# A change to a kernel

A Trainium2 kernel in raw Bass. Each change is traced through the code before it is run; then its result is given, and at the end why.

## The inputs

The reference program's inputs, by name, type and shape:

~~~text
L0_attn_a_hidden_states: float32 [2, 512, 256]
L0_attn_a_x_proj_w: float32 [48, 256]
L0_attn_a_dt_proj_w: float32 [256, 16]
L0_attn_a_dt_proj_b: float32 [256]
L0_attn_a_A_log: float32 [256, 16]
L0_attn_a_D: float32 [256]
L0_attn_b_gamma: float32 [256]
L0_attn_b_Wq: float32 [256, 2048]
L0_attn_b_Wkv: float32 [256, 256]
L0_attn_b_Wo: float32 [2048, 256]
L0_ffn_gate_w: float32 [16, 256]
L0_ffn_Wg: float32 [16, 256, 128]
L0_ffn_Wu: float32 [16, 256, 128]
L0_ffn_Wd: float32 [16, 128, 256]
L0_ffn_sWg: float32 [256, 256]
L0_ffn_sWu: float32 [256, 256]
L0_ffn_sWd: float32 [256, 256]
L1_attn_a_Wq: float32 [2048, 256]
L1_attn_a_Wk: float32 [512, 256]
L1_attn_a_Wv: float32 [512, 256]
L1_attn_a_Wo: float32 [256, 2048]
L1_attn_b_wq: float32 [256, 2048]
L1_attn_b_wk: float32 [256, 2048]
L1_attn_b_wv: float32 [256, 2048]
L1_attn_b_wo: float32 [2048, 256]
L1_ffn_gate_w: float32 [64, 256]
L1_ffn_w_gate: float32 [64, 256, 176]
L1_ffn_w_up: float32 [64, 256, 176]
L1_ffn_w_down: float32 [64, 176, 256]
L1_ffn_sw_gate: float32 [256, 352]
L1_ffn_sw_up: float32 [256, 352]
L1_ffn_sw_down: float32 [352, 256]
~~~

## The kernel

This version passes the check below. Parts that the changes do not touch are left out, as marked.

~~~python
from contextlib import ExitStack
import concourse.bass as bass
from concourse import mybir
F32 = mybir.dt.float32
BF16 = mybir.dt.bfloat16
F32R = mybir.dt.float32r
ALU = mybir.AluOpType
ACT = mybir.ActivationFunctionType
AX = mybir.AxisListType
P = 128
T, H = 1024, 256
SEQ = 512
NSEQ = T // SEQ
NT, NC = T // P, H // P
EPS = 1e-5
HEADS = 16
N_STATE, DT_RANK = 16, 16
XROWS = 3 * 2 * N_STATE + DT_RANK
# ... lines 19 to 24 left out
GE = P // CAP
# ... lines 26 to 28 left out
class Count:
    def __init__(self, nc, name, prime=0):
        self.sem = nc.alloc_semaphore(f"{name}_{nc.next_id()}")
        self.prime = prime
def sbuf(nc, name, shape, dtype):
    return nc.sbuf_tensor(f"{name}_{nc.next_id()}", shape, dtype)
def psum(nc, name, shape, dtype):
    return nc.psum_tensor(f"{name}_{nc.next_id()}", shape, dtype)
def wait(eng, count, n, i=0, per=0):
    if isinstance(i, int):
        n += i * per
        if n > 0:
            eng.wait_ge(count.sem, n + count.prime)
    else:
        assert n + count.prime > 0, (count.sem, n)
        eng.wait_ge(count.sem, i * per + (n + count.prime))
# ... lines 45 to 47 left out
class Norm:
    def __init__(self, nc, g, turn, gamma=None, again=False, split=False):
        self.g, self.turn, self.gamma, self.split = g, turn, gamma, split
        self.rounds = 2 if again else 1
        self.stats, self.moments, self.rooted, self.over, self.normed, self.turned = (
            Count(nc, n) for n in ("stats", "moments", "rooted", "over", "normed", "turned"))
        self.kept = [Count(nc, "kept_first"), Count(nc, "kept_second")]
        self.high, self.low = Count(nc, "high"), Count(nc, "low")
        self.counts = [self.stats, self.moments, self.rooted, self.over, self.normed, self.turned,
                       *self.kept, self.high, self.low]
    def wait_xt(self, eng):
        for s in range(NSEQ):
            eng.wait_ge(self.kept[s].sem, NC)
    def wait_parts(self, eng, s=NSEQ - 1):
        eng.wait_ge(self.low.sem, NC * (s + 1))
    def wait_xn(self, eng):
        eng.wait_ge(self.normed.sem, NT * self.rounds)
    def vector(self, dve):
        g, half = self.g, NT // 2
        for r in range(self.rounds):
            src = g.xn if r else g.x
            for h in range(2):
                if r:
                    dve.wait_ge(self.normed.sem, NT + half * (h - 1))
                for t in range(h * half, (h + 1) * half):
                    dve.bn_stats(g.bn[:, t, :], src[:, t, :]).then_inc(self.stats.sem, 1)
                for t in range(h * half, (h + 1) * half):
                    dve.wait_ge(self.stats.sem, NT * r + t + 1)
                    dve.bn_aggr(g.mv[:, t, :], g.bn[:, t, :]).then_inc(self.moments.sem, 1)
            for h in range(2):
                cut = slice(h * half, (h + 1) * half)
                dve.wait_ge(self.rooted.sem, 2 * r + h + 1)
                dve.reciprocal(g.rstd[:, cut], g.std[:, cut]).then_inc(self.over.sem, 1)
                dve.wait_ge(self.over.sem, 2 * r + h + 1)
                dve.wait_ge(self.moments.sem, NT * r + (h + 1) * half)
                for t in range(h * half, (h + 1) * half):
                    dve.tensor_scalar(g.xn[:, t, :], src[:, t, :], g.mv[:, t, 0:1], g.rstd[:, t:t + 1],
                                      ALU.subtract, ALU.mult).then_inc(self.normed.sem, 1)
        for j in range(NC):
            if self.split:
                self.part_low(dve, 0, j)
            self.keep(dve, 1, j)
        for j in range(NC if self.split else 0):
            self.part_low(dve, 1, j)
    def part_low(self, dve, s, c):
        g, cut = self.g, slice(s * SEQ, (s + 1) * SEQ)
        dve.wait_ge(self.high.sem, s * NC + c + 1)
        dve.tensor_tensor(g.xl[:, c, cut], g.xt[:, c, cut], g.xh[:, c, cut].bitcast(F32), ALU.subtract) \
            .then_inc(self.low.sem, 1)
    def keep(self, eng, s, c):
        src, dst = self.turn[:, c, s * SEQ:(s + 1) * SEQ], self.g.xt[:, c, s * SEQ:(s + 1) * SEQ]
        gamma = None if self.gamma is None else self.gamma[:, c:c + 1]
        eng.wait_ge(self.turned.sem, (s * NC + c + 1) * (NT // 2))
        if s == 0:
            op = eng.activation(dst, src, ACT.Copy) if gamma is None else \
                eng.activation(dst, src, ACT.Copy, scale=gamma)
        else:
            op = eng.tensor_copy(dst, src) if gamma is None else eng.tensor_scalar(dst, src, gamma, None, ALU.mult)
        op.then_inc(self.kept[s].sem, 1)
    def roots(self, act):
        g, half = self.g, NT // 2
        for r in range(self.rounds):
            for h in range(2):
                cut = slice(h * half, (h + 1) * half)
                act.wait_ge(self.moments.sem, NT * r + (h + 1) * half)
                if r:
                    act.wait_ge(self.over.sem, h + 1)
                act.activation(g.std[:, cut], g.mv[:, cut, 1], ACT.Sqrt, bias=g.eps[:, 0:1]) \
                    .then_inc(self.rooted.sem, 1)
    def keeps(self, act):
        g = self.g
        for s in range(NSEQ):
            for c in range(NC):
                if s == 0:
                    self.keep(act, 0, c)
                if self.split:
                    act.wait_ge(self.kept[s].sem, c + 1)
                    cut = slice(s * SEQ, (s + 1) * SEQ)
                    act.activation(g.xh[:, c, cut], g.xt[:, c, cut], ACT.Copy).then_inc(self.high.sem, 1)
    def tensor(self, pe):
        g, half = self.g, NT // 2
        for s in range(NSEQ):
            for c in range(NC):
                for t in range(s * half, (s + 1) * half):
                    pe.wait_ge(self.normed.sem, NT * (self.rounds - 1) + t + 1)
# ... lines 133 to 169 stand in the diff
            sp.dma_start(dtw[:, :], d["dtw"]).then_inc(c["loaded"].sem, 16)
            sp.dma_start(vecs[:, :], d["vecs"]).then_inc(c["loaded"].sem, 16)
            sp.dma_start(pick1[:, :], d["pick"]).then_inc(c["loaded"].sem, 16)
# ... lines 173 to 193 stand in the diff
            norm.wait_xt(pe)
# ... lines 195 to 286 stand in the diff
            norm.wait_xt(dve)
# ... lines 288 to 296 stand in the diff
            link(dve.tensor_tensor(rest[:, :], rows[0:A3, :], part[:, :], ALU.subtract))
            link(dve.tensor_copy(part[:, :], rest[:, :]))
# ... lines 299 to 345 stand in the diff
def mixture(nc, g, d):
    c = {n: Count(nc, n, p) for n, p in (
        ("loaded", 0), ("gu_even", 0), ("gu_odd", 0), ("d_even", 0), ("d_odd", 0), ("logits", 0), ("gates", 0),
        ("own", 0), ("gu_high", 2), ("gu_low", 2), ("d_high", 2), ("d_low", 2),
        ("inner", 4), ("silu", 4), ("prod", 4), ("high", 4), ("low", 4), ("down", 4), ("added", 4))}
    gu_full, d_full = (c["gu_even"], c["gu_odd"]), (c["d_even"], c["d_odd"])
    GU = 2 * NC * FF0
    LAST = NU0 // 2 - 1
    with (
        sbuf(nc, "router", [P, NC, NE0], F32) as router,
        sbuf(nc, "gu", [P, 2, GU], F32) as gu,
        sbuf(nc, "gu_hi", [P, 2, GU], F32R) as gu_hi,
        sbuf(nc, "gu_lo", [P, 2, GU], F32R) as gu_lo,
        sbuf(nc, "wd", [P, 2, H], F32) as wd,
        sbuf(nc, "wd_hi", [P, 2, H], F32R) as wd_hi,
        sbuf(nc, "wd_lo", [P, 2, H], F32R) as wd_lo,
        sbuf(nc, "score", [P, NT, NE0], F32) as score,
        sbuf(nc, "left", [P, NT, NE0], F32) as left,
        sbuf(nc, "top", [P, NT, 8], F32) as top,
        sbuf(nc, "total", [P, NT], F32) as total,
        sbuf(nc, "weight", [P, NT, NU0], F32) as weight,
        sbuf(nc, "silu", [P, NSEQ, SEQ], F32) as silu,
        sbuf(nc, "inner", [P, NSEQ, SEQ], F32) as inner,
        sbuf(nc, "inner_hi", [P, 2, T], F32R) as inner_hi,
        sbuf(nc, "inner_lo", [P, 2, T], F32R) as inner_lo,
        psum(nc, "gate", [P, NSEQ, SEQ], F32) as gate,
        psum(nc, "up", [P, NSEQ, SEQ], F32) as up,
        psum(nc, "outs", [P, NT, H], F32) as outs,
        nc.Block() as block,
    ):
        norm = Norm(nc, g, outs[:, :, :].rearrange("p (c a) h -> p c (a h)", c=NC), split=True)
        @block.sync
        def _(sp):
            sp.dma_start(router[:, :, :], d["router0"]).then_inc(c["loaded"].sem, 16)
            with sp.Fori(0, NU0 // 2) as i:
                for k in range(2):
                    src = d["w0"][bass.ds(2 * i + k, 1)].rearrange("o p n -> p (o n)")
                    wait(sp, c["gu_low"], k - 1, i, 2)
                    sp.dma_start(gu[:, k, :], src[:, 0:GU]).then_inc(gu_full[k].sem, 16)
                    wait(sp, c["d_low"], k - 1, i, 2)
                    sp.dma_start(wd[:, k, :], src[:, GU:]).then_inc(d_full[k].sem, 16)
        @block.tensor
        def _(pe):
            pe.sem_inc(c["down"].sem, c["down"].prime)
            pe.sem_inc(c["inner"].sem, c["inner"].prime)
            norm.tensor(pe)
            pe.wait_ge(c["loaded"].sem, 16)
            norm.wait_xt(pe)
            for t in range(NT):
                for kc in range(NC):
                    last = pe.matmul(outs[:, 0, t * NE0:(t + 1) * NE0], g.xt[:, kc, t * P:(t + 1) * P],
                                     router[:, kc, :], start=(kc == 0), stop=(kc == NC - 1))
            last.then_inc(c["logits"].sem, 1)
            def gate_up(i, n):
                k = n % 2
                wait(pe, c["gu_low"], n + 1, i, 2)
                for s in range(NSEQ):
                    if isinstance(i, int) and i == n == 0:
                        norm.wait_parts(pe, s)
                    wait(pe, c["prod"], 2 * n - 1 + s, i, 4)
                    cut = slice(s * SEQ, (s + 1) * SEQ)
                    for which, to in enumerate((gate, up)):
                        for kc in range(NC):
                            col = slice((which * NC + kc) * FF0, (which * NC + kc + 1) * FF0)
                            pe.matmul(to[:, s, :], gu_hi[:, k, col], g.xh[:, kc, cut], start=(kc == 0), stop=False)
                            pe.matmul(to[:, s, :], gu_hi[:, k, col], g.xl[:, kc, cut], start=False, stop=False)
                            last = pe.matmul(to[:, s, :], gu_lo[:, k, col], g.xh[:, kc, cut],
                                             start=False, stop=(kc == NC - 1))
                    last.then_inc(c["inner"].sem, 1)
            def down(i, n):
                k = n % 2
                wait(pe, c["d_low"], n + 1, i, 2)
                for t in range(NT):
                    if t % 4 == 0:
                        wait(pe, c["low"], 2 * n + t // 4 + 1, i, 4)
                    if t % 2 == 0:
                        wait(pe, c["added"], 4 * n - 3 + t // 2, i, 8)
                    cut = slice(t * P, (t + 1) * P)
# ... lines 424 to 430 left out
            with pe.Fori(0, LAST) as i:
# ... lines 432 to 434 left out
            gate_up(LAST, 1)
            down(LAST, 0)
            down(LAST, 1)
        @block.scalar
        def _(act):
            for n in ("silu", "high", "gu_high", "d_high"):
                act.sem_inc(c[n].sem, c[n].prime)
            def split_gu(i, n):
                wait(act, gu_full[n % 2], 16 * (n // 2) + 16, i, 16)
                wait(act, c["inner"], 2 * n - 2, i, 4)
                act.activation(gu_hi[:, n % 2, :], gu[:, n % 2, :], ACT.Copy).then_inc(c["gu_high"].sem, 1)
            def split_d(i, n):
                wait(act, d_full[n % 2], 16 * (n // 2) + 16, i, 16)
                wait(act, c["down"], 2 * n - 2, i, 4)
                act.activation(wd_hi[:, n % 2, :], wd[:, n % 2, :], ACT.Copy).then_inc(c["d_high"].sem, 1)
            def inner_values(i, n):
                for s in range(NSEQ):
                    wait(act, c["inner"], 2 * n + s + 1, i, 4)
                    wait(act, c["prod"], 2 * n - 1 + s, i, 4)
                    act.activation(silu[:, s, :], gate[:, s, :], ACT.Silu).then_inc(c["silu"].sem, 1)
                for s in range(NSEQ):
                    wait(act, c["prod"], 2 * n + s + 1, i, 4)
                    wait(act, c["down"], 2 * n - 3 + s, i, 4)
                    act.activation(inner_hi[:, n % 2, s * SEQ:(s + 1) * SEQ], inner[:, s, :], ACT.Copy) \
# ... lines 459 to 468 left out
            with act.Fori(0, LAST) as i:
# ... lines 470 to 473 left out
            split_d(LAST, 1)
            inner_values(LAST, 1)
        @block.gpsimd
        def _(pool):
            pool.sem_inc(c["gu_low"].sem, c["gu_low"].prime)
            pool.sem_inc(c["d_low"].sem, c["d_low"].prime)
# ... lines 480 to 490 left out
            with pool.Fori(0, LAST) as i:
# ... lines 492 to 494 left out
            split_d(LAST, 1)
        @block.vector
        def _(dve):
            for n in ("prod", "low", "added"):
                dve.sem_inc(c[n].sem, c[n].prime)
            norm.vector(dve)
            def inner_values(i, n):
                for s in range(NSEQ):
                    wait(dve, c["silu"], 2 * n + s + 1, i, 4)
                    wait(dve, c["low"], 2 * n - 1 + s, i, 4)
                    dve.tensor_tensor(inner[:, s, :], silu[:, s, :], up[:, s, :], ALU.mult) \
                        .then_inc(c["prod"].sem, 1)
            def inner_low(i, n, s):
                wait(dve, c["high"], 2 * n + s + 1, i, 4)
                cut = slice(s * SEQ, (s + 1) * SEQ)
                dve.tensor_tensor(inner_lo[:, n % 2, cut], inner[:, s, :], inner_hi[:, n % 2, cut].bitcast(F32),
                                  ALU.subtract).then_inc(c["low"].sem, 1)
            def add(i, n, half):
                for t in range(4 * half, 4 * half + 4):
                    if t % 4 == 0:
                        wait(dve, c["down"], 2 * n + t // 4 + 1, i, 4)
                    if t % 2 == 0:
                        wait(dve, c["added"], 4 * n - 3 + t // 2, i, 8)
                    e = bass.ds(2 * i + n, 1)
                    last = dve.scalar_tensor_tensor(g.x[:, t, :], outs[:, t, :], weight[:, t, e],
                                                    g.x[:, t, :], ALU.mult, ALU.add)
                    if t % 2 == 1:
                        last.then_inc(c["added"].sem, 1)
            own = [0]
            def link(op):
                own[0] += 1
                op.then_inc(c["own"].sem, 1)
                dve.wait_ge(c["own"].sem, own[0])
            dve.memset(weight[:, :, NE0:], 1.0)
            dve.wait_ge(c["gates"].sem, 1)
            for t in range(NT):
                op = dve.max(top[:, t, :], score[:, t, :])
                if t == NT - 1:
                    link(op)
            for t in range(NT):
                op = dve.match_replace(left[:, t, :], top[:, t, :], score[:, t, :], -1.0)
                if t == NT - 1:
                    link(op)
            link(dve.scalar_tensor_tensor(left[:, :, :], left[:, :, :], 0.0, score[:, :, :], ALU.is_lt, ALU.mult))
            link(dve.reduce_sum(total[:, :], left[:, :, :], axis=AX.X))
            link(dve.tensor_scalar(total[:, :], total[:, :], 1e-6, None, ALU.add))
            link(dve.reciprocal(total[:, :], total[:, :]))
            link(dve.tensor_scalar(total[:, :], total[:, :], ROUTED_SCALE, None, ALU.mult))
            link(dve.tensor_tensor(weight[:, :, 0:NE0], left[:, :, :],
                                   total[:, :].unsqueeze(2).broadcast_to([P, NT, NE0]), ALU.mult))
# ... lines 545 to 547 left out
            with dve.Fori(0, LAST) as i:
                for n in range(2):
# ... lines 550 to 552 left out
                    add(i, n, 0)
                    add(i, n, 1)
            inner_values(LAST, 1)
            inner_low(LAST, 1, 0)
            inner_low(LAST, 1, 1)
            for n in range(2):
                add(LAST, n, 0)
                add(LAST, n, 1)
    finish(nc, [*c.values(), *norm.counts])
def attention(nc, g, d, name, kv_every, window, gamma=None, again=False):
    UNITS = HEADS * NSEQ
    U = 4 if kv_every == 4 else 2
# ... lines 565 to 569 left out
    NG = len(groups)
    keys = [list(range(max(0, t - 1) if window else 0, t + 1)) for t in range(NQ)]
    cols, psum_col, width = [], [], []
    for gr in groups:
        at = 0
# ... lines 575 to 600 left out
    PAIRED = kv_every == 1
    PTW = 2 * P if window else SEQ
    VBANK = window
    with ExitStack() as ctx:
        def sb(name, shape, dtype):
            return ctx.enter_context(sbuf(nc, name, shape, dtype))
# ... lines 607 to 631 left out
        block = ctx.enter_context(nc.Block())
        norm = Norm(nc, g, banks[:, 0:4, :].rearrange("p (c s) n -> p c (s n)", c=NC), gamma=gamma, again=again,
                    split=True)
# ... lines 635 to 645 left out
        def turned_by(n, gi):
            own = [j for j in range(NG) if mover[j] == mover[gi]]
# ... lines 648 to 655 left out
        def _(sp):
            def load(i, h):
                at = bass.ds(i * U + h, 1) if not isinstance(i, int) else slice(i * U + h, i * U + h + 1)
# ... lines 659 to 662 left out
                sp.dma_start(wo[:, h % 2:h % 2 + 1, :], d[name + "_o"][:, at, :]).then_inc(wo_full[h % 2].sem, 16)
                if has_kv(NSEQ * h) and kv_every < HEADS:
                    kvh = h // kv_every
                    at = bass.ds(i * (U // kv_every) + kvh, 1)
# ... lines 667 to 676 left out
            for h in range(U):
                load(0, h)
                if h == 0:
                    sp.dma_start(ropes[:, 0], d["rope_q"]).then_inc(c["loaded"].sem, 16)
                    sp.dma_start(ropes[:, 1], d["rope_k"]).then_inc(c["loaded"].sem, 16)
                    sp.dma_start(mask1[:, :, :], d["mask"].rearrange("p (a n) -> p a n", a=2)).then_inc(c["loaded"].sem, 16)
# ... lines 683 to 686 left out
        def _(pe):
            for n in ("proj", "vproj", "scores", "turned", "values"):
                pe.sem_inc(c[n].sem, c[n].prime)
# ... lines 690 to 722 left out
            def value_step(i, q):
# ... lines 724 to 726 left out
                for j in range(2):
                    at = s * SEQ + (2 * half + j) * P
# ... lines 729 to 735 left out
            def score(i, m, gi):
# ... lines 737 to 741 left out
                for t in groups[gi]:
                    out = s_bank[gi][:, psum_col[t]:psum_col[t] + len(keys[t]) * P]
                    n = max(len(keys[t]), 2) * P
                    wide = s_bank[gi][:, psum_col[t]:psum_col[t] + n]
# ... lines 746 to 754 left out
            def turn(i, n, gi):
# ... lines 756 to 761 left out
                cnt, at, per = turned_by(j // NG, j % NG)
                wait(pe, cnt, at, i, per)
                at = 0
# ... lines 765 to 769 left out
                last.then_inc(c["turned"].sem, 1)
            def sum_values(i, n):
                s = n % NSEQ
                for e in sorted(set(mover)):
                    own = [j for j in range(NG) if mover[j] == e]
                    wait(pe, c["pt_" + e], (n + 1) * len(own), i, BODY * len(own))
# ... lines 776 to 784 left out
                for j, x in enumerate(order):
                    to = min(x + 2, NQ) * P if window else SEQ
                    at = n // NSEQ % 2 * P if PAIRED else 0
# ... lines 788 to 804 left out
            def slot(i, n):
# ... lines 806 to 810 left out
                if static and i == 0 and n == -1:
                    pe.wait_ge(c["ready"].sem, 1)
# ... lines 813 to 847 left out
        def move_turned(eng, i, n, gi):
            s = n % NSEQ
            wait(eng, c["turned"], NG * n + gi + 1, i, NG * BODY)
            wait(eng, c["values"], n - 1, i, BODY)
            at = 0
# ... lines 853 to 868 left out
        def _(act):
            for n in ("swapped", "part_high", "expd", "pt_a", "okept", "vkept", "wq_high", "wk_high", "wv_high"):
                act.sem_inc(c[n].sem, c[n].prime)
            def weights_high(i, m):
# ... lines 873 to 875 left out
                act.activation(wq_hi[:, h % 2], wq[:, h % 2], ACT.Copy).then_inc(c["wq_high"].sem, 1)
# ... lines 877 to 892 left out
            def value_weights_high(i, h):
# ... lines 894 to 896 left out
                act.activation(wv_hi[:, :, k * P:(k + 1) * P], wkv[:, k, 1], ACT.Copy).then_inc(c["wv_high"].sem, 1)
# ... lines 898 to 909 left out
            def exps(i, m, gi):
                s = m % NSEQ
                wait(act, c["peak"], NG * m + gi + 1, i, NG * BODY)
                wait(act, c["turned"], NG * (m - 2) + gi + 1, i, NG * BODY)
# ... lines 914 to 918 left out
            def slot(i, n):
# ... lines 920 to 941 left out
                if live(n):
# ... lines 943 to 945 left out
                    at = bass.ds(i * U + h, 1) if not static else slice(i * U + h, i * U + h + 1)
                    act.activation(o[:, at, s * SEQ:(s + 1) * SEQ].rearrange("p a n -> p (a n)"), o_bank,
                                   ACT.Copy).then_inc(c["okept"].sem, 1)
# ... lines 949 to 956 left out
            def o_high(u):
# ... lines 958 to 960 left out
                act.activation(o_stage[0][:, u % 2], o_half(u), ACT.Copy).then_inc(c["o_high"].sem, 1)
# ... lines 962 to 976 left out
        def _(dve):
            norm.vector(dve)
            dve.wait_ge(c["loaded"].sem, 48)
            dve.tensor_scalar(mask[:, :, :], mask1[:, :, :], NEG, None, ALU.mult) \
                .then_inc(c["ready"].sem, 1)
            for n in ("cosed", "sined", "part_low", "pt_v", "wo_low"):
                dve.sem_inc(c[n].sem, c[n].prime)
# ... lines 984 to 1070 left out
        def _(pool):
            for n in ("rotated", "wq_low", "wk_low", "wv_low"):
                pool.sem_inc(c[n].sem, c[n].prime)
# ... lines 1074 to 1084 left out
            def norms(i, m, gi):
                s = m % NSEQ
                wait(pool, c["recip"], NG * m + gi + 1, i, NG * BODY)
                pool.sem_inc(c["turns"].sem, 1)
                for t in groups[gi]:
                    part = prob[:, s, cols[t]:cols[t] + len(keys[t]) * P]
# ... lines 1091 to 1128 left out
def capacity_mixture(nc, g, d):
# ... lines 1130 to 1141 left out
    with ExitStack() as ctx:
        def sb(name, shape, dtype):
            return ctx.enter_context(sbuf(nc, name, shape, dtype))
# ... lines 1145 to 1148 left out
        own = sb("own", [P, GE * 3], F32)
# ... lines 1150 to 1170 left out
        pick = sb("pick", [P, 2, NT, P], BF16)
# ... lines 1172 to 1181 left out
        acc = ctx.enter_context(psum(nc, "acc", [P, NT, H], F32))
        banks = ctx.enter_context(psum(nc, "banks", [P, 4, SEQ], F32))
        block = ctx.enter_context(nc.Block())
# ... lines 1185 to 1191 left out
        def _(sp):
            for to, name in ((router[:, :, :], "router1"), (ranks1[:, :], "before"), (slot1[:, :], "slot1"),
                             (own[:, :], "own")):
                sp.dma_start(to, d[name]).then_inc(c["loaded"].sem, 16)
            sp.dma_start(shgu[:, :, :, :], d["shared1_gu"].rearrange("p a c n -> p a c n")).then_inc(c["shared_w"].sem, 16)
            sp.dma_start(shd[:, :, :], d["shared1_d"]).then_inc(c["shared_w"].sem, 16)
            with sp.Fori(0, NG1 // BODY) as i:
                for k in range(BODY):
                    at = bass.ds(BODY * i + k, 1)
# ... lines 1201 to 1209 left out
        def _(pe):
            for n in ("inner", "down", "gathered", "weighed", "spread0", "spread1", "turned", "summed"):
                pe.sem_inc(c[n].sem, c[n].prime)
            norm.tensor(pe)
            norm.wait_xt(pe)
            pe.wait_ge(c["loaded"].sem, 64)
# ... lines 1216 to 1246 left out
            for t in range(NT):
# ... lines 1248 to 1250 left out
                for j in range(NSH):
                    pe.matmul(acc[:, t, :], shin_hi[:, j, cut], shd_hi[:, j, :],
                              start=(j == 0 and t % 2 == 0), stop=True, skip_group_check=True)
                    pe.matmul(acc[:, t, :], shin_hi[:, j, cut], shd_lo[:, j, :], start=False, stop=True,
                              skip_group_check=True)
                    pe.matmul(acc[:, t, :], shin_lo[:, j, cut], shd_hi[:, j, :], start=False, stop=True,
                              skip_group_check=True)
# ... lines 1258 to 1268 left out
            def weigh(i, m):
                k = m % 2
                wait(pe, c["sloted"], m, i, BODY)
                at = bass.ds(BODY * i + m, 1) if not isinstance(i, int) else slice(BODY * i + m, BODY * i + m + 1)
# ... lines 1273 to 1276 left out
            def spread(i, m, half):
                k = m % 2
                if half == 0:
                    wait(pe, c["picked"], m + 1, i, BODY)
                wait(pe, c["kept1" if half == 0 else "kept0"], m + half, i, BODY)
                for j in range(4):
                    t = 4 * half + j
                    last = pe.matmul(b_spread[:, j * P:(j + 1) * P], pick[:, k, t, :], g.identb[:, :],
                                     start=True, stop=True)
                last.then_inc(c[f"spread{half}"].sem, 1)
# ... lines 1287 to 1298 left out
            def turn(i, n):
                wait(pe, c["acted"], n + 1, i, BODY)
                wait(pe, c["split"], n, i, BODY)
                for j in range(2):
                    last = pe.transpose(b_turn[:, j * P:(j + 1) * P], acted[:, j * HF1:(j + 1) * HF1], g.ident[:, :])
                last.then_inc(c["turned"].sem, 1)
# ... lines 1305 to 1314 left out
            def sum_up(i, n):
                k = n % 2
                wait(pe, c["split"], n + 1, i, BODY)
# ... lines 1318 to 1323 left out
                last.then_inc(c["summed"].sem, 1)
# ... lines 1325 to 1349 left out
        def _(act):
            for n in ("buffered", "silu", "moved", "kept1"):
                act.sem_inc(c[n].sem, c[n].prime)
# ... lines 1353 to 1355 left out
            for t in range(NT):
                last = act.activation(score[:, t, 0:NE1], banks[:, 0, t * NE1:(t + 1) * NE1], ACT.Exp,
                                      bias=peak[:, t:t + 1], accum_out=sums[:, t:t + 1])
            last.then_inc(c["expd"].sem, 1)
            for n in range(NSH * NSEQ + 1):
# ... lines 1361 to 1364 left out
                if n == 1:
                    norm.wait_xn(act)
                    act.activation(x_hi[:, :, :], g.xn[:, :, :], ACT.Copy).then_inc(c["xpart"].sem, 1)
# ... lines 1368 to 1372 left out
            def slot(i, n):
# ... lines 1374 to 1383 left out
                if live(i, n):
                    wait(act, c["turned"], n + 1, i, BODY)
# ... lines 1386 to 1388 left out
                if live(i, n + 1):
                    m = n + 1
                    wait(act, c["spread1"], m + 1, i, BODY)
                    wait(act, c["summed"], m - 1, i, BODY)
                    act.activation(pickt[:, m % 2, SEQ:T], b_spread, ACT.Copy).then_inc(c["kept1"].sem, 1)
# ... lines 1394 to 1416 left out
        def _(dve):
            for n in ("picked", "paired", "sloted", "kept0", "acted", "split"):
                dve.sem_inc(c[n].sem, c[n].prime)
            done = [0]
            def link(op):
                done[0] += 1
                op.then_inc(c["own_v"].sem, 1)
                dve.wait_ge(c["own_v"].sem, done[0])
            norm.vector(dve)
            norm.wait_xn(dve)
            def shared_product(n):
                dve.wait_ge(c["ssilu"].sem, n + 1)
                wait(dve, c["slow"], n - 1)
                dve.tensor_tensor(shinner[:, n % 2, :], shsilu[:, n % 2, :],
                                  b_sh[:, (n % 2) * 2 + 1, :], ALU.mult).then_inc(c["sprod"].sem, 1)
            dve.memset(score[:, :, NE1:], SENTINEL)
            dve.memset(prior[:, 0, :], 0.0)
            dve.wait_ge(c["loaded"].sem, 64)
# ... lines 1435 to 1478 left out
            dve.sem_inc(c["parted"].sem, 1)
            def picks(i, m):
                wait(dve, c["spread1"], m - 1, i, BODY)
                at = bass.ds((BODY * i + m) * GE, GE) if not isinstance(i, int) \
# ... lines 1483 to 1487 left out
            def pairs(i, q, half):
                if half == 0:
                    wait(dve, c["gathered"], q, i, 1)
                at = bass.ds((2 * i + 2 * q) * GE, 2 * GE) if not isinstance(i, int) \
                    else slice((2 * i + 2 * q) * GE, (2 * i + 2 * q + 2) * GE)
                cut = slice(half * NT // 2, (half + 1) * NT // 2)
                dve.tensor_tensor(pair[:, cut, :].rearrange("p t (e s) -> p t e s", s=CAP),
                                  place[:, cut, at].unsqueeze(3).broadcast_to([P, NT // 2, 2 * GE, CAP]),
                                  slot1[:, :].unsqueeze(1).unsqueeze(1)
                                  .broadcast_to([P, NT // 2, 2 * GE, CAP]), ALU.is_equal).then_inc(c["paired"].sem, 1)
            def slot(i, n):
                if n % 2 == 0 and live(i, n + 2):
                    pairs(i, (n + 2) // 2, 0)
                if live(i, n):
                    wait(dve, c["silu"], n + 1, i, BODY)
                    wait(dve, c["turned"], n, i, BODY)
                    dve.tensor_tensor(acted[:, :], silu[:, :], b_inner[:, FF1:2 * FF1], ALU.mult) \
                        .then_inc(c["acted"].sem, 1)
                if live(i, n + 1):
                    m = n + 1
                    wait(dve, c["spread0"], m + 1, i, BODY)
                    wait(dve, c["summed"], m - 1, i, BODY)
                    dve.tensor_copy(pickt[:, m % 2, 0:SEQ], b_spread).then_inc(c["kept0"].sem, 1)
                    wait(dve, c["weighed"], m + 1, i, BODY)
                    wait(dve, c["split"], m - 1, i, BODY)
# ... lines 1513 to 1517 left out
                if live(i, n):
# ... lines 1519 to 1521 left out
                    wait(dve, c["summed"], n - 1, i, BODY)
                    dve.tensor_scalar(y[:, :], b_out, wslot[:, k:k + 1], None, ALU.mult).then_inc(c["chain"].sem, 1)
# ... lines 1524 to 1526 left out
                    dve.tensor_tensor(yparts[:, k, 1, :], y[:, :], yparts[:, k, 0, :].bitcast(F32), ALU.subtract) \
                        .then_inc(c["split"].sem, 1)
# ... lines 1529 to 1541 left out
            wait(dve, c["summed"], NG1)
# ... lines 1543 to 1548 left out
def hybrid_layers_kernel(nc, ins, out):
# ... lines 1550 to 1553 left out
        nc.sbuf_tensor("xt", [P, NC, T], F32) as g.xt,
        nc.sbuf_tensor("xh", [P, NC, T], F32R) as g.xh,
        nc.sbuf_tensor("xl", [P, NC, T], F32R) as g.xl,
        nc.sbuf_tensor("ident", [P, P], F32) as g.ident,
        nc.sbuf_tensor("identb", [P, P], BF16) as g.identb,
        nc.sbuf_tensor("zeros", [P, SEQ], BF16) as g.zeros,
# ... lines 1560 to 1566 left out
    ):
        loaded, = counts = [Count(nc, "loaded")]
        with nc.Block() as block:
            @block.sync
            def _(sp):
                sp.dma_start(g.x[:, :, :], ins["x"]).then_inc(loaded.sem, 16)
                sp.dma_start(g.ident[:, :], ins["ident"]).then_inc(loaded.sem, 16)
                sp.dma_start(g.gamma[:, :], ins["gamma"]).then_inc(loaded.sem, 16)
                sp.wait_ge(loaded.sem, 48)
            @block.vector
            def _(dve):
# ... lines 1578 to 1580 left out
                dve.wait_ge(loaded.sem, 48)
# ... lines 1582 to 1599 left out
def kernel(**inputs):
# ... lines 1601 to 1618 left out
    dtw = np.zeros((XROWS, H), np.float32)
# ... lines 1620 to 1624 left out
    arrays["pick"] = np.tile(np.eye(2 * N_STATE, dtype=np.float32), (3, 1))
    gate, up, down = (a["L0_ffn_" + n] for n in ("Wg", "Wu", "Wd"))
    sgate, sup, sdown = (a["L0_ffn_s" + n] for n in ("Wg", "Wu", "Wd"))
    gate = np.concatenate([gate, sgate.reshape(H, 2, FF0).transpose(1, 0, 2)])
# ... lines 1629 to 1676 left out
~~~

## The check

Each version is built for the chip and then run in the instruction-level simulator with its race detector on. The run must end, and the outputs must be finite and agree with the reference within bounds. A version can fail by a data race, a semaphore race, a deadlock, NaN or inf, wrong values, a read of memory that it has not written, or a refusal by the build. The simulator fills memory that was never written with NaN and refuses most reads of bytes that still belong to an earlier tile. The race detector takes semaphore waits and drains, with what follows from them, as order. Queue order serves between TensorE's matmuls and transposes, except in the row-tile case below; on another engine it does not order a compute instruction's write after an earlier compute instruction's read, whatever the distance. It also counts as data races, when nothing orders them, two engines on one PSUM bank and 32-partition quadrant, reads included; two matmuls from different row tiles of one tiling mode into one bank and quadrant; and two Pool instructions in which different Q7 cores both read or both write the same 16 partitions, the cores being counted from each operand's start partition. A wait on an engine's compute instruction covers its earlier compute instructions. Most reads of SBUF or PSUM bytes last written under another tensor's name are refused, padding included.

## Change 1, to the kernel above

~~~diff
--- before.py
+++ after.py
@@ -133,37 +133,48 @@
                     pe.transpose(self.turn[:, c, t * P:(t + 1) * P], g.xn[:, t, c * P:(c + 1) * P],
                                  g.ident[:, :]).then_inc(self.turned.sem, 1)
 def selective_scan(nc, g, d):
-    c = {n: Count(nc, n, p) for n, p in (
-        ("loaded", 0), ("projected", 0), ("rows", 0), ("split", 0), ("dt", 0), ("soft_v", 0),
-        ("size", 0), ("relu", 0), ("nega", 0), ("e", 0), ("lg", 0), ("over", 0), ("main", 0),
-        ("ready", 0), ("spread_b", 0), ("spread_c", 0), ("copied", 0), ("decay", 0), ("driven", 0), ("state", 4),
-        ("read", 4), ("summed", 4), ("gated", 0), ("turned", 0), ("zeroed", 0), ("selected", 0), ("added", 0))}
+    c = {n: Count(nc, n) for n in (
+        "loaded", "projected", "rows", "split", "dt", "own", "size", "relu", "nega", "minus", "e", "lg", "over", "main",
+        "ready", "spread_b", "spread_c", "copied", "decay", "driven", "state", "read", "summed", "gated", "turned",
+        "selected", "paced")}
     HALF = 2 * N_STATE
-    with (
-        sbuf(nc, "xw", [P, NC, XROWS], F32) as xw,
-        sbuf(nc, "dtw", [XROWS, H], F32) as dtw,
-        sbuf(nc, "vecs", [P, 2 * NC + NC * N_STATE], F32) as vecs,
-        sbuf(nc, "pick1", [3 * HALF, HALF], F32) as pick1,
-        sbuf(nc, "pick", [3 * HALF, HALF, P], BF16) as pick,
-        sbuf(nc, "rows", [XROWS, T], F32) as rows,
-        sbuf(nc, "rest", [3 * HALF, T], F32) as rest,
-        sbuf(nc, "part", [3 * HALF, T], BF16) as part,
-        sbuf(nc, "stack", [3 * HALF, T], BF16) as stack,
-        sbuf(nc, "nega", [P, NC, N_STATE], F32) as nega,
-        sbuf(nc, "delta", [P, NC, T], F32) as delta,
-        sbuf(nc, "du", [P, NC, T], F32) as du,
-        sbuf(nc, "decay", [P, 2, NC, T], F32) as decay,
-        sbuf(nc, "drive", [P, 2, NC, T], F32) as drive,
-        sbuf(nc, "state", [P, 2, NC, T], F32) as state,
-        sbuf(nc, "term", [P, 2, NC, T], F32) as term,
-        sbuf(nc, "cs", [P, 2, T], F32) as cs,
-        psum(nc, "acc", [P, NC, T], F32) as acc,
-        psum(nc, "wide", [P, 2, T], F32) as wide,
-        nc.Block() as block,
-    ):
+    A3 = 3 * HALF
+    with ExitStack() as ctx:
+        def sb(name, shape, dtype):
+            return ctx.enter_context(sbuf(nc, name, shape, dtype))
+        def ps(name, shape, dtype):
+            return ctx.enter_context(psum(nc, name, shape, dtype))
+        xw = sb("xw", [P, NC, XROWS], F32)
+        dtw = sb("dtw", [XROWS, H], F32)
+        vecs = sb("vecs", [P, 2 * NC + NC * N_STATE], F32)
+        pick1 = sb("pick1", [A3, HALF], F32)
+        pick = sb("pick", [A3, HALF, P], BF16)
+        rows = sb("rows", [XROWS, T], F32)
+        rest = sb("rest", [A3, T], F32)
+        part = sb("part", [A3, T], BF16)
+        stack = sb("stack", [A3, T], BF16)
+        nega = sb("nega", [P, NC, N_STATE], F32)
+        size = sb("size", [P, NC, T], F32)
+        e = sb("e", [P, NC, T], F32)
+        lg = sb("lg", [P, NC, T], F32)
+        relu = sb("relu", [P, NC, T], F32)
+        lost = sb("lost", [P, NC, T], F32)
+        delta = sb("delta", [P, NC, T], F32)
+        du = sb("du", [P, NC, T], F32)
+        drive = sb("drive", [P, 2, T], F32)
+        state = sb("state", [P, 2, T], F32)
+        term = sb("term", [P, 2, T], F32)
+        cs = sb("cs", [P, 2, T], F32)
+        mixed = sb("mixed", [P, NC, T], F32)
+        acc = ps("acc", [P, T], F32)
+        decay = ps("decay", [P, T], F32)
+        wide = ps("wide", [P, 2, T], F32)
+        block = ctx.enter_context(nc.Block())
         norm = Norm(nc, g, wide)
         bias, dvec, alog = vecs[:, 0:NC], vecs[:, NC:2 * NC], vecs[:, 2 * NC:].rearrange("p (c n) -> p c n", c=NC)
-        size, e, lg, relu, over, lost = decay[:, 0], decay[:, 1], drive[:, 0], drive[:, 1], state[:, 0], state[:, 1]
+        LAST = N_STATE // 2 - 1
+        def seq(s):
+            return slice(s * SEQ, (s + 1) * SEQ)
         @block.sync
         def _(sp):
             sp.dma_start(xw[:, :, :], d["xw"]).then_inc(c["loaded"].sem, 16)
@@ -173,21 +184,23 @@
         @block.gpsimd
         def _(pool):
             pool.wait_ge(c["loaded"].sem, 64)
-            pool.tensor_copy(pick[:, :, :], pick1[:, :].unsqueeze(2).broadcast_to([3 * HALF, HALF, P])) \
+            pool.tensor_copy(pick[:, :, :], pick1[:, :].unsqueeze(2).broadcast_to([A3, HALF, P])) \
                 .then_inc(c["selected"].sem, 1)
             for dc in range(NC):
                 pool.wait_ge(c["relu"].sem, dc + 1)
                 pool.wait_ge(c["lg"].sem, dc + 1)
                 pool.tensor_tensor(relu[:, dc, :], relu[:, dc, :], lg[:, dc, :], ALU.add).then_inc(c["main"].sem, 1)
-            pool.sem_inc(c["read"].sem, c["read"].prime)
-            with pool.Fori(0, N_STATE // 2) as i:
-                for k in range(2):
-                    for dc in range(NC):
-                        wait(pool, c["state"], 2 * k + dc + 1, i, 4)
-                        wait(pool, c["copied"], k + 1, i, 2)
-                        wait(pool, c["summed"], 2 * k + dc - 3, i, 4)
-                        pool.tensor_tensor(term[:, k, dc, :], state[:, k, dc, :], cs[:, k, :], ALU.mult) \
-                            .then_inc(c["read"].sem, 1)
+            def read(i, u):
+                k = u % 2
+                wait(pool, c["state"], 2 * u + 2, i, 4)
+                wait(pool, c["copied"], u + 1, i, 2)
+                wait(pool, c["summed"], u - 1, i, 2)
+                pool.tensor_tensor(term[:, k, :], state[:, k, :], cs[:, k, :], ALU.mult).then_inc(c["read"].sem, 1)
+            read(0, 0)
+            read(0, 1)
+            with pool.Fori(0, N_STATE - 1) as i:
+                read(i, 2)
+                read(i, 3)
         @block.tensor
         def _(pe):
             norm.tensor(pe)
@@ -195,92 +208,101 @@
             pe.wait_ge(c["loaded"].sem, 64)
             for s in range(NSEQ):
                 for kc in range(NC):
-                    last = pe.matmul(acc[0:XROWS, 0, s * SEQ:(s + 1) * SEQ], xw[:, kc, :],
-                                     g.xt[:, kc, s * SEQ:(s + 1) * SEQ], start=(kc == 0), stop=(kc == NC - 1))
+                    last = pe.matmul(acc[0:XROWS, seq(s)], xw[:, kc, :],
+                                     g.xt[:, kc, seq(s)], start=(kc == 0), stop=(kc == NC - 1))
                 last.then_inc(c["projected"].sem, 1)
             pe.wait_ge(c["rows"].sem, 2)
             for dc in range(NC):
                 for s in range(NSEQ):
-                    pe.matmul(wide[:, dc, s * SEQ:(s + 1) * SEQ], dtw[:, dc * P:(dc + 1) * P],
-                              rows[:, s * SEQ:(s + 1) * SEQ], start=True, stop=True).then_inc(c["dt"].sem, 1)
-            for dc in range(NC):
+                    pe.matmul(wide[:, dc, seq(s)], dtw[:, dc * P:(dc + 1) * P],
+                              rows[:, seq(s)], start=True, stop=True).then_inc(c["dt"].sem, 1)
+            def clear(dc):
                 for s in range(NSEQ):
-                    pe.matmul(acc[:, dc, s * SEQ:(s + 1) * SEQ], g.zeros[:, 0:P], g.zeros[:, :],
-                              start=True, stop=True)
-            pe.sem_inc(c["summed"].sem, c["summed"].prime)
-            pe.wait_ge(c["split"].sem, 1)
-            pe.wait_ge(c["selected"].sem, 1)
-            def spread(i, n):
+                    pe.matmul(acc[:, seq(s)], g.zeros[:, 0:P], g.zeros[:, :], start=True, stop=True)
+            def spread(i, u, n):
                 for which in range(2):
                     if which == 0:
-                        wait(pe, c["driven"], NC * n, i, 2 * NC)
+                        wait(pe, c["driven"], u, i, 2)
                     else:
-                        wait(pe, c["copied"], n, i, 2)
+                        wait(pe, c["copied"], u, i, 2)
                     for s in range(NSEQ):
                         row = 2 * i + (n + which * N_STATE)
                         at = slice(row, row + 1) if isinstance(i, int) else bass.ds(row, 1)
                         lhs = pick[:, at, :].rearrange("p o m -> p (o m)")
-                        last = pe.matmul(wide[:, which, s * SEQ:(s + 1) * SEQ], lhs,
-                                         stack[:, s * SEQ:(s + 1) * SEQ], start=True, stop=True)
+                        last = pe.matmul(wide[:, which, seq(s)], lhs, stack[:, seq(s)], start=True, stop=True)
                     last.then_inc(c["spread_c" if which else "spread_b"].sem, 1)
-            def add_terms(i, k):
-                for dc in range(NC):
-                    wait(pe, c["read"], 2 * k + dc + 1, i, 4)
-                    for s in range(NSEQ):
-                        last = pe.matmul(acc[:, dc, s * SEQ:(s + 1) * SEQ], g.ident[:, :],
-                                         term[:, k, dc, s * SEQ:(s + 1) * SEQ], start=False, stop=True,
-                                         skip_group_check=True)
-                    last.then_inc(c["summed"].sem, 1)
-            pe.wait_ge(c["relu"].sem, 2)
-            LAST = N_STATE // 2 - 1
-            spread(0, 0)
-            with pe.Fori(0, LAST) as i:
-                for k in range(2):
-                    spread(i, k + 1)
-                    add_terms(i, k)
-            spread(LAST, 1)
-            add_terms(LAST, 0)
-            add_terms(LAST, 1)
-            for t in range(NT):
-                for dc in range(NC):
-                    if dc == 0:
-                        pe.wait_ge(c["gated"].sem, NSEQ * NC)
-                    last = pe.transpose(wide[:, t // 4, (t % 4) * H + dc * P:(t % 4) * H + (dc + 1) * P],
-                                        state[:, 0, dc, t * P:(t + 1) * P], g.ident[:, :])
-                last.then_inc(c["turned"].sem, 1)
+            def add_terms(i, u):
+                wait(pe, c["read"], u + 1, i, 2)
+                for s in range(NSEQ):
+                    last = pe.matmul(acc[:, seq(s)], g.ident[:, :], term[:, u % 2, seq(s)], start=False, stop=True,
+                                     skip_group_check=True)
+                last.then_inc(c["summed"].sem, 1)
+            pe.wait_ge(c["split"].sem, 1)
+            pe.wait_ge(c["selected"].sem, 1)
+            pe.wait_ge(c["relu"].sem, NC)
+            spread(0, 0, 0)
+            for dc in range(NC):
+                if dc:
+                    pe.wait_ge(c["gated"].sem, NSEQ * dc)
+                clear(dc)
+                base = dc * N_STATE
+                with pe.Fori(0, LAST) as i:
+                    for k in range(2):
+                        spread(i, base + k + 1, k + 1)
+                        add_terms(i, base + k)
+                spread(LAST, base + 1, 1)
+                add_terms(LAST, base)
+                if dc < NC - 1:
+                    spread(0, base + N_STATE, 0)
+                add_terms(LAST, base + 1)
+            pe.wait_ge(c["driven"].sem, NC * N_STATE)
+            pe.wait_ge(c["copied"].sem, NC * N_STATE)
+            for dc in range(NC):
+                for t in range(NT):
+                    pe.wait_ge(c["gated"].sem, NSEQ * dc + t // 4 + 1)
+                    pe.transpose(wide[:, t // 4, (t % 4) * H + dc * P:(t % 4) * H + (dc + 1) * P],
+                                 mixed[:, dc, t * P:(t + 1) * P], g.ident[:, :]).then_inc(c["turned"].sem, 1)
         @block.scalar
         def _(act):
             norm.roots(act)
             norm.keeps(act)
             for s in range(NSEQ):
                 act.wait_ge(c["projected"].sem, s + 1)
-                act.activation(rows[:, s * SEQ:(s + 1) * SEQ], acc[0:XROWS, 0, s * SEQ:(s + 1) * SEQ],
-                               ACT.Copy).then_inc(c["rows"].sem, 1)
+                act.activation(rows[:, seq(s)], acc[0:XROWS, seq(s)], ACT.Copy).then_inc(c["rows"].sem, 1)
+            act.preload_act_table_set("natural_log_exp_and_others")
             act.wait_ge(c["loaded"].sem, 64)
+            act.activation(nega[:, :, :], alog, ACT.Exp).then_inc(c["nega"].sem, 1)
             for dc in range(NC):
                 act.wait_ge(c["dt"].sem, 2 * dc + 2)
                 act.activation(size[:, dc, :], wide[:, dc, :], ACT.Abs, bias=bias[:, dc:dc + 1]) \
                     .then_inc(c["size"].sem, 1)
-            act.activation(nega[:, :, :], alog, ACT.Exp).then_inc(c["nega"].sem, 1)
-            for dc in range(NC):
+                act.activation(relu[:, dc, :], wide[:, dc, :], ACT.Relu, bias=bias[:, dc:dc + 1]) \
+                    .then_inc(c["relu"].sem, 1)
                 act.wait_ge(c["size"].sem, dc + 1)
                 act.activation(e[:, dc, :], size[:, dc, :], ACT.Exp, scale=-1.0).then_inc(c["e"].sem, 1)
-            for dc in range(NC):
                 act.wait_ge(c["e"].sem, dc + 1)
                 act.activation(lg[:, dc, :], e[:, dc, :], ACT.Ln, bias=g.one[:, 0:1]).then_inc(c["lg"].sem, 1)
+                act.wait_ge(c["lg"].sem, dc + 1)
+                act.activation(size[:, dc, :], lg[:, dc, :], ACT.Exp, scale=-1.0).then_inc(c["over"].sem, 1)
+            act.wait_ge(c["minus"].sem, 1)
+            def decays(i, dc, n):
+                u = dc * N_STATE + n
+                at = slice(n, n + 1) if isinstance(i, int) else bass.ds(2 * i + n, 1)
+                for s in range(NSEQ):
+                    wait(act, c["state"], 2 * u - 1 + s, i, 4)
+                    act.sem_inc(c["paced"].sem, 1)
+                    act.activation(decay[:, seq(s)], delta[:, dc, seq(s)], ACT.Exp, scale=nega[:, dc, at]) \
+                        .then_inc(c["decay"].sem, 1)
+                wait(act, c["spread_c"], u + 1, i, 2)
+                wait(act, c["read"], u - 1, i, 2)
+                act.activation(cs[:, u % 2, :], wide[:, 1, :], ACT.Copy).then_inc(c["copied"].sem, 1)
             for dc in range(NC):
-                act.wait_ge(c["lg"].sem, dc + 1)
-                act.activation(over[:, dc, :], lg[:, dc, :], ACT.Exp, scale=-1.0).then_inc(c["over"].sem, 1)
-            act.wait_ge(c["ready"].sem, NC)
-            with act.Fori(0, N_STATE // 2) as i:
-                for k in range(2):
-                    for dc in range(NC):
-                        wait(act, c["state"], 2 * k + dc - 3, i, 4)
-                        act.activation(decay[:, k, dc, :], delta[:, dc, :], ACT.Exp,
-                                       scale=nega[:, dc, bass.ds(2 * i + k, 1)]).then_inc(c["decay"].sem, 1)
-                    wait(act, c["spread_c"], k + 1, i, 2)
-                    wait(act, c["read"], 2 * k - 2, i, 4)
-                    act.activation(cs[:, k, :], wide[:, 1, :], ACT.Copy).then_inc(c["copied"].sem, 1)
+                act.wait_ge(c["ready"].sem, dc + 1)
+                decays(0, dc, 0)
+                decays(0, dc, 1)
+                with act.Fori(0, LAST) as i:
+                    decays(i, dc, 2)
+                    decays(i, dc, 3)
         @block.vector
         def _(dve):
             norm.vector(dve)
@@ -288,9 +310,8 @@
             n = [0]
             def link(op):
                 n[0] += 1
-                op.then_inc(c["soft_v"].sem, 1)
-                dve.wait_ge(c["soft_v"].sem, n[0])
-            A3 = 3 * HALF
+                op.then_inc(c["own"].sem, 1)
+                dve.wait_ge(c["own"].sem, n[0])
             dve.wait_ge(c["rows"].sem, 2)
             link(dve.tensor_copy(part[:, :], rows[0:A3, :]))
             dve.tensor_copy(stack[0:HALF, :], part[0:HALF, :])
@@ -299,47 +320,45 @@
             dve.tensor_copy(stack[HALF:2 * HALF, :], part[HALF:2 * HALF, :])
             link(dve.tensor_tensor(rest[:, :], rest[:, :], part[:, :], ALU.subtract))
             dve.tensor_copy(stack[2 * HALF:A3, :], rest[2 * HALF:A3, :]).then_inc(c["split"].sem, 1)
-            for dc in range(NC):
-                dve.wait_ge(c["size"].sem, dc + 1)
-                dve.tensor_scalar(relu[:, dc, :], wide[:, dc, :], bias[:, dc:dc + 1], 0.0, ALU.add, ALU.max) \
-                    .then_inc(c["relu"].sem, 1)
             dve.wait_ge(c["nega"].sem, 1)
-            link(dve.tensor_scalar(nega[:, :, :], nega[:, :, :], -1.0, None, ALU.mult))
+            dve.tensor_scalar(nega[:, :, :], nega[:, :, :], -1.0, None, ALU.mult).then_inc(c["minus"].sem, 1)
             for dc in range(NC):
                 dve.wait_ge(c["e"].sem, dc + 1)
                 link(dve.tensor_scalar(lost[:, dc, :], e[:, dc, :], 1.0, 1.0, ALU.add, ALU.subtract))
                 link(dve.tensor_tensor(lost[:, dc, :], e[:, dc, :], lost[:, dc, :], ALU.subtract))
-            for dc in range(NC):
                 dve.wait_ge(c["over"].sem, dc + 1)
-                link(dve.tensor_tensor(lost[:, dc, :], lost[:, dc, :], over[:, dc, :], ALU.mult))
+                link(dve.tensor_tensor(lost[:, dc, :], lost[:, dc, :], size[:, dc, :], ALU.mult))
                 dve.wait_ge(c["main"].sem, dc + 1)
                 link(dve.tensor_tensor(delta[:, dc, :], relu[:, dc, :], lost[:, dc, :], ALU.add))
                 dve.tensor_tensor(du[:, dc, :], delta[:, dc, :], g.xt[:, dc, :], ALU.mult).then_inc(c["ready"].sem, 1)
             dve.wait_ge(c["ready"].sem, NC)
-            dve.sem_inc(c["state"].sem, c["state"].prime)
-            with dve.Fori(0, N_STATE // 2) as i:
-                for k in range(2):
-                    wait(dve, c["spread_b"], k + 1, i, 2)
-                    for dc in range(NC):
-                        wait(dve, c["state"], 2 * k + dc - 3, i, 4)
-                        dve.tensor_tensor(drive[:, k, dc, :], du[:, dc, :], wide[:, 0, :], ALU.mult) \
-                            .then_inc(c["driven"].sem, 1)
-                        wait(dve, c["decay"], 2 * k + dc + 1, i, 4)
-                        dve.memset(decay[:, k, dc, 0:T:SEQ], 0.0).then_inc(c["zeroed"].sem, 1)
-                        wait(dve, c["zeroed"], 2 * k + dc + 1, i, 4)
-                        wait(dve, c["driven"], 2 * k + dc + 1, i, 4)
-                        wait(dve, c["read"], 2 * k + dc - 3, i, 4)
-                        dve.tensor_tensor_scan(state[:, k, dc, :], decay[:, k, dc, :], drive[:, k, dc, :], 0.0,
-                                               ALU.mult, ALU.add).then_inc(c["state"].sem, 1)
+            def scan(i, dc, n):
+                u, k = dc * N_STATE + n, n % 2
+                wait(dve, c["spread_b"], u + 1, i, 2)
+                wait(dve, c["state"], 2 * u - 2, i, 4)
+                dve.tensor_tensor(drive[:, k, :], du[:, dc, :], wide[:, 0, :], ALU.mult).then_inc(c["driven"].sem, 1)
+                wait(dve, c["driven"], u + 1, i, 2)
+                wait(dve, c["read"], u - 1, i, 2)
+                for s in range(NSEQ):
+                    wait(dve, c["decay"], 2 * u + s + 1, i, 4)
+                    dve.tensor_tensor_scan(state[:, k, seq(s)], decay[:, seq(s)], drive[:, k, seq(s)], 0.0,
+                                           ALU.mult, ALU.add).then_inc(c["state"].sem, 1)
+            def gate(dc):
+                wait(dve, c["summed"], (dc + 1) * N_STATE)
+                for s in range(NSEQ):
+                    dve.scalar_tensor_tensor(mixed[:, dc, seq(s)], g.xt[:, dc, seq(s)], dvec[:, dc:dc + 1],
+                                             acc[:, seq(s)], ALU.mult, ALU.add).then_inc(c["gated"].sem, 1)
             for dc in range(NC):
-                wait(dve, c["summed"], 2 * N_STATE - NC + dc + 1)
-                wait(dve, c["read"], 2 * N_STATE)
-                for s in range(NSEQ):
-                    cut = slice(s * SEQ, (s + 1) * SEQ)
-                    dve.scalar_tensor_tensor(state[:, 0, dc, cut], g.xt[:, dc, cut], dvec[:, dc:dc + 1],
-                                             acc[:, dc, cut], ALU.mult, ALU.add).then_inc(c["gated"].sem, 1)
+                scan(0, dc, 0)
+                scan(0, dc, 1)
+                if dc:
+                    gate(dc - 1)
+                with dve.Fori(0, LAST) as i:
+                    scan(i, dc, 2)
+                    scan(i, dc, 3)
+            gate(NC - 1)
             for t in range(0, NT, 2):
-                dve.wait_ge(c["turned"].sem, t + 2)
+                dve.wait_ge(c["turned"].sem, NT + t + 2)
                 x2 = g.x[:, t:t + 2, :].rearrange("p a h -> p (a h)")
                 dve.tensor_tensor(x2, x2, wide[:, t // 4, (t % 4) * H:(t % 4 + 2) * H], ALU.add)
     finish(nc, [*c.values(), *norm.counts])
~~~

### Trace

1. The diff, hunk by hunk.
 - Declarations: all primes become 0; `soft_v`, `zeroed`, `added` go; `own`, `minus`, `paced` come. `size`, `e`, `lg`, `relu`, `lost` and `mixed` become separate SBUF tensors; `drive`, `state`, `term` shrink to [P, 2, T]. PSUM is `acc` [P, T], `decay` [P, T], `wide` [P, 2, T].
 - Pool: units u = 0..31 through `read(i, u)`; waits on `state`, `copied`, `summed`, increments `read`.
 - PE: one `acc` per channel chunk dc, cleared by `clear(dc)` after `gated`; `spread(i, u, n)`, `add_terms(i, u)`; final transposes read `mixed`.
 - ACT: softplus reordered, Relu moved here, `over` written into `size`, `decays(i, dc, n)` into PSUM.
 - DVE: `scan(i, dc, n)`, one scan per sequence; `gate(dc)` placed inside the dc loop; final adds wait on `turned`.

2. Space. In fp32, [P, NC, T] and [P, 2, T] are 8 KiB per partition. The old large group was delta, du (16), decay, drive, state, term (64), cs (8) = 88 KiB. The new one is size, e, lg, relu, lost, delta, du, mixed (64) plus drive, state, term, cs (32) = 96 KiB. Growth is 8 KiB; the total cannot be formed from the printed lines. PSUM: acc 4 KiB, decay 4 KiB, wide 8 KiB = 16 KiB, exactly eight banks, as before.

3. Operand legality. `tensor_tensor_scan(state, decay, drive)` has one PSUM input, and `scalar_tensor_tensor` in `gate` has only `acc` in PSUM. The Trainium skill (PSUM page) allows VectorE one PSUM tensor input, and fp32 writes from ScalarE, which `decay` is. Pool touches only `state`, `cs`, `term`, `relu`, `lg` and `pick`, all SBUF. These are legal.

4. Setup ordering. Could the Exp into `size` on ACT overwrite bytes still being read? Its reader is the `e` activation, and `act.wait_ge(c["e"].sem, dc + 1)` comes before. DVE reads `size` after `over` ≥ dc+1, and no later ACT write hits that dc. Pool adds into `relu` after `relu` and `lg` reach dc+1. DVE negates `nega` after `nega` ≥ 1, and ACT uses it after `minus` ≥ 1. The first spread writes `wide` banks that Abs and Relu read; `pe.wait_ge(c["relu"].sem, NC)` covers both reads. All closed.

5. Build assertion in `wait`: with a register `i`, n + prime must exceed 0. The smallest values are: Pool u = 2 gives summed 1; PE base 0 gives driven 1, copied 1, read 1; ACT u = 2 gives state 3, read 1; DVE u = 2 gives state 2, read 1. No assertion fires.

6. First trips of the unit pipeline. Unit 0: PE `spread(0, 0, 0)` gives spread_b = 1, spread_c = 1. DVE drives (driven 1); ACT writes decay halves 0 and 1; DVE scans each after decay ≥ 1 and ≥ 2, so state = 2. ACT copies cs, copied = 1. Pool reads after state ≥ 2 and copied ≥ 1. Unit 1: PE waits driven ≥ 1 and copied ≥ 1, then spread_b = 2. This flows.

7. Is `decay` overwritten while scanned? ACT for unit u, half s waits state ≥ 2u-1+s, which is the scan of unit u-1, half s. For u = 5, s = 1 that is 10, the tenth scan, unit 4 half 1. The other half is another bank. Buffers with two slots: drive waits state ≥ 2u-2 (units up to u-2 scanned); state and cs wait read ≥ u-1; term waits summed ≥ u-1. Closed.

8. Middle and last trips for dc = 0. PE loop i = 0..6, k = 0, 1 spreads units 1..14; `spread(LAST, base + 1, 1)` waits 1 + 14 = 15 and spreads unit 15, row 15. `add_terms(LAST, base)` waits read ≥ 15. `spread(0, base + N_STATE, 0)` is unit 16, waiting driven ≥ 16 and copied ≥ 16. `add_terms(LAST, base + 1)` waits read ≥ 16, after which summed = 16. DVE's loop i = 0..6 does units 2..15. Pool's loop is 15 trips, units 2..31. The totals match.

9. The crossing into dc = 1, PE side. The increments of spread_b so far are units 0..16, so 17. Next come `if dc: pe.wait_ge(c["gated"].sem, NSEQ * dc)`, i.e. gated ≥ 2, then `clear(1)`, and only then in the loop at i = 0, k = 0 `spread(i, base + k + 1, k + 1)`, unit 17, which raises spread_b to 18.

10. DVE side. Who raises gated to 2? Only `gate(0)`, two increments. It stands in the dc = 1 trip, after `scan(0, dc, 0)` and `scan(0, dc, 1)`. `scan(0, 1, 0)` has u = 16 and waits spread_b ≥ 17, which is met. `scan(0, 1, 1)` has u = 17 and runs `wait(dve, c["spread_b"], u + 1, i, 2)` with i = 0: spread_b ≥ 18. The count is 17.

11. Can anything else raise spread_b? `.then_inc(c["spread_c" if which else "spread_b"].sem, 1)` in `spread` is its only increment, prime is 0, and no other spread is issued before the gated wait. So PE holds at gated ≥ 2 with gated = 0, and DVE holds at spread_b ≥ 18 before reaching `gate(0)`. Each needs the other to pass, on every schedule.

12. Other engines at that point: ACT does `decays(0, 1, 0)`, then for unit 17 halts at spread_c ≥ 18, also 17. Pool finishes unit 16 and halts at state ≥ 36. They follow the same cycle.

13. Could a race come first? Before the stop, `acc` is written by PE only; ACT read its projection rows before `rows` ≥ 2, which PE awaited before `clear(0)`. The unit 16 spread rewrites `wide` after driven 16 and copied 16. Each semaphore has one incrementing engine apart from the DMA count `loaded`, awaited at its full 64. `paced` is never awaited. Nothing is found.

14. Later places, never reached: the transposes wait driven and copied ≥ 32 and the relevant gated count; the DVE adds wait turned ≥ NT + t + 2. They look consistent, but do not matter.

15. Weighing. The cycle of steps 9 to 11 is certain: PE waits for a gate that DVE has placed behind unit 17, whose spread PE has placed behind the gate. No earlier race, refusal or unwritten read was found. The forecast is a hang in the scan section at the boundary between the two channel chunks.

Verdict before the run: it deadlocks (chance of passing: 2 in 100).

### Result

The version deadlocked.

~~~text
DeadlockException: Deadlock detected!
simulate(): machine quiescent with 9 timeline(s) still parked — deadlock:
  Core 0: DVE waits for PE, PE waits for DVE.
  The program has branches, so an instruction said to be still to come may never run.
  Core 0: DVE is stuck at I-781 (EventSemaphore, just before kernel.py:339): spread_b_104 (Sem115) is 17 and must be >= 18. PE I-359 (Matmult, kernel.py:232) would add 1, but comes 7 instructions after I-338, where PE is stuck; 2 more instructions would add to it.
  Core 0: PE is stuck at I-338 (Matmult, kernel.py:221): gated_112 (Sem123) is 0 and must be >= 2. DVE I-790 (TensorScalarPtr, kernel.py:349) would add 1, but comes 5 instructions after I-781, where DVE is stuck; 3 more instructions would add to it.
  Core 0: ACT is stuck at I-566 (EventSemaphore, just before kernel.py:298): spread_c_105 (Sem116) is 17 and must be >= 18. PE I-368 (Matmult, kernel.py:232) would add 1, but comes 10 instructions after I-338, where PE is stuck; 2 more instructions would add to it.
  Core 0: SP is stuck at I-864 (EventSemaphore, just after kernel.py:183): barrier_Pool_Activation_PE_DVE_SP_release (Sem97) is 0 and must be >= 1. PL I-867 (EventSemaphore, just before kernel.py:46) would add 4, but comes 8 instructions after I-197, where PL is stuck; 16 more instructions would add to it.
  Core 0: PL is stuck at I-197 (RegisterAlu, just before kernel.py:198): state_109 (Sem120) is 34 and must be >= 36. DVE I-786 (TensorScalarPtr, ker
~~~

## Trying a fix

Steps 9 to 11 found it: PE parked with `gated_112` 0 of 2, DVE with `spread_b_104` 17 of 18. The placing of `gate(dc - 1)` behind `scan(0, dc, 1)` is the fault; it must follow unit 16, whose spread precedes PE's wait. The message is cut at Pool.

~~~diff
--- before.py
+++ after.py
@@ -351,7 +351,7 @@
             for dc in range(NC):
                 scan(0, dc, 0)
-                scan(0, dc, 1)
                 if dc:
                     gate(dc - 1)
+                scan(0, dc, 1)
                 with dve.Fori(0, LAST) as i:
                     scan(i, dc, 2)
~~~

After unit 16, `gate(0)` needs summed 16, which rests on Pool's unit 15 and on `add_terms(LAST, base + 1)`; neither needs unit 17. Then gated reaches 2, PE clears `acc` and spreads unit 17. Counts and space stay as they were. The risk is a fault in the second chunk or the final transposes, never reached before; their waits on driven 32, copied 32 and turned NT + t + 2 agree with the increments, so a pass is likely. Chance of passing: 90 in 100.

The patched version passed the check.

The pass confirms that moving `gate(dc - 1)` ahead of `scan(0, dc, 1)` cures the cycle in the simulator; the patched version was not run on a chip. "It must follow unit 16" is false: `gate(0)` waits only for `summed` ≥ 16, so by the printed waits it could also stand before `scan(0, dc, 0)` (not run). Given up is only unit 17's place ahead of the gate.

## Why change 1 failed

The deciding rule comes from the code: each engine follows its own stream, and neither `gated` nor `spread_b` has another incrementer. Before the change, `acc` held both channel chunks, so PE waited for `gated` only after every term was summed. A chip would hang too. The Trainium skill's hang-debugging page names unsatisfiable semaphore waits as a cause of hangs.

The trace in hindsight. The forecast was right, by the real cause; steps 9 to 11 decided it, and step 12's ACT and Pool stops are confirmed as well. A side statement is false: step 3 says "Pool touches only `state`, `cs`, `term`, `relu`, `lg` and `pick`", but `pool.tensor_copy(pick[:, :, :], pick1[:, :]...` also reads `pick1`. That is SBUF too, so the legality finding stands. Step 6 also puts the wait on `copied` before `spread_b` = 2; in `spread` only the wait on `driven` stands before those matmuls, and the wait on `copied` comes before the ones that raise `spread_c`. The runs settle that the space which step 2 could not total is enough, since the kernel was built and simulated. Step 13's claim that nothing races before the stop agrees with the first run, and the pass of the patched version bears out step 14's view of the later places.

To carry over. When an accumulator is reused across chunks and its evacuation is placed between pipelined units, list both engines' order at the chunk boundary. Check that the producer issues every unit the consumer demands before evacuating ahead of its own wait for that evacuation.
